# A change to a kernel

A Trainium2 kernel in raw Bass. Each change is traced through the code before it is run; then its result is given, and at the end why.

## The inputs

From the reference program:

~~~python
kernel_name = 'mk_conv_seq_d1_conv_nhwc96_r2_b53883'
~~~

The reference program's inputs, by name, type and shape:

~~~text
x: float32 [4, 128, 128, 48]
L0_conv_norm1_g: float32 [48]
L0_conv_norm1_b: float32 [48]
L0_conv_qkv_w: float32 [48, 144]
L0_conv_qkv_b: float32 [144]
L0_conv_proj_w: float32 [48, 48]
L0_conv_proj_b: float32 [48]
L0_conv_rel_bias_table: float32 [225, 3]
L0_conv_norm2_g: float32 [48]
L0_conv_norm2_b: float32 [48]
L0_conv_fc1_w: float32 [48, 192]
L0_conv_fc1_b: float32 [192]
L0_conv_fc2_w: float32 [192, 48]
L0_conv_fc2_b: float32 [48]
~~~

## The kernel

This version passes the check below. Parts that the changes do not touch are left out, as marked.

~~~python
from contextlib import ExitStack
import numpy as np
import concourse.bass as bass
from concourse import mybir
from concourse.alu_op_type import AluOpType as ALU
F32 = mybir.dt.float32
F32R = mybir.dt.float32r
ACT = mybir.ActivationFunctionType
AX = mybir.AxisListType
IMAGES, H, W, C = 4, 128, 128, 48
WIN = 8
TOK = WIN * WIN
HEADS = 3
HD = C // HEADS
HID = 4 * C
SCALE = HD ** -0.5
EPS = 1e-5
STRIPES = IMAGES * H // WIN
BATCHES = STRIPES // 2
QUADS = 8
HALF = 4
C2 = 2 * C
ROW = 2 * WIN * C
REL = 2 * WIN - 1
TABLE = REL * REL
CHUNKS = 2 * HID // 128
MIX = 2 * 2 * HD + 2
V_BUFS = 4
HIGH, LOW = 0, 1
PARTS = ((HIGH, LOW), (LOW, HIGH), (HIGH, HIGH))
GROUPS = 2 * WIN
def swin_block(nc, x, n1g, n1b, qkvw, qkvb, projw, projb, table, n2g, n2b, w1, b1, w2, b2, out):
    with ExitStack() as ctx:
        def sb(name, shape, dtype=F32):
            return ctx.enter_context(nc.sbuf_tensor(name, shape, dtype))
        def ps(name):
            return ctx.enter_context(nc.psum_tensor(name, [128, 512], F32))
        def sem(name):
            return ctx.enter_context(nc.semaphore(name))
# ... lines 40 to 49 left out
        centred = sb("centred", [128, GROUPS, C])
        normed = sb("normed", [128, WIN, C2])
        tokens_t = sb("tokens_t", [C2 + 1, QUADS, 2 * TOK])
        tokens_r = sb("tokens_r", [C2 + 1, 2, QUADS, 2 * TOK], F32R)
        q_blocks = sb("q_blocks", [C2, 2, 2, 2, TOK])
        k_blocks = sb("k_blocks", [C2, 2, 2, HEADS, TOK])
        v_blocks = sb("v_blocks", [128, V_BUFS, HEADS, MIX])
        row_top = sb("row_top", [128, 2, 2 * HEADS])
        lowered = sb("lowered", [128, 2, HEADS, TOK])
        probs = sb("probs", [128, HEADS, 2, TOK])
        probs_t = sb("probs_t", [128, HEADS, 128])
        inv_sum = sb("inv_sum", [128, HEADS, 2])
        heads = sb("heads", [128, 2, 2, HEADS, HD])
        heads_t = sb("heads_t", [C2 + 1, WIN, QUADS * 2 * WIN])
        tokens2_t = sb("tokens2_t", [C2 + 1, 2, 2, HALF * 128], F32R)
        hidden = sb("hidden", [128, 2, CHUNKS, HALF * 128])
        wqkv = sb("wqkv", [C2 + 1, 3 * C2])
        wqk_r = sb("wqk_r", [C2 + 1, 2, 2 * C2], F32R)
# ... lines 68 to 71 left out
        wproj_in = sb("wproj_in", [C2, C])
        wfc1_r = sb("wfc1_r", [C2 + 1, 2, 2 * HID], F32R)
        wfc2 = sb("wfc2", [128, CHUNKS, C2])
        fc2_bias = sb("fc2_bias", [128, C])
        gains = sb("gains", [C2, 2])
# ... lines 77 to 83 left out
        pos = sb("pos", [128, 2, HEADS * TOK], F32R)
        ident = sb("ident", [128, 128])
        flip = sb("flip", [128, 2, TOK])
        flip_r = sb("flip_r", [128, 2 * TOK], F32R)
        row_mask = sb("row_mask", [C2, HEADS, 2])
        q_mask = sb("q_mask", [C2, 2])
        turn_ps = ps("turn_ps")
        q_ps = ps("q_ps")
        kv_ps = ps("kv_ps")
# ... lines 93 to 96 left out
        fc1_ps = [q_ps, kv_ps, probs_t_ps]
        fc2_ps = scores_ps
        zeroed = sem("zeroed")
        weights_in = sem("weights_in")
        weights_ok = sem("weights_ok")
# ... lines 102 to 123 left out
        lowered_ok = sem("lowered_ok")
        probs_ok = sem("probs_ok")
        probs_turned = sem("probs_turned")
        first_t_ok = sem("first_t_ok")
        probs_t_ok = sem("probs_t_ok")
        mixed_mm = sem("mixed_mm")
        inv_ok = sem("inv_ok")
        heads_ok = sem("heads_ok")
# ... lines 132 to 134 left out
        x2_ok = sem("x2_ok")
        stats2_ok = sem("stats2_ok")
        normed2_ok = sem("normed2_ok")
        biased2_ok = sem("biased2_ok")
        small2_step = sem("small2_step")
        turned2 = sem("turned2")
        tokens2_high = sem("tokens2_high")
        tokens2_t_ok = sem("tokens2_t_ok")
        fc1_mm = sem("fc1_mm")
        hidden_ok = sem("hidden_ok")
        fc2_mm = sem("fc2_mm")
        out_ok = sem("out_ok")
        stored = sem("stored")
        N_WEIGHT_DMAS = 29
        SMALL_STEPS = 10
        def wait(eng, semaphore, count):
            if not (isinstance(count, int) and count <= 0):
                eng.wait_ge(semaphore, count)
        def batches(eng, body):
            body(0, True, False)
            with eng.Fori(1, BATCHES - 1) as n:
                body(n, False, False)
            body(BATCHES - 1, False, True)
        def x2_batch(n):
            return x2[:, bass.ds(n * ROW, ROW)].rearrange("p (a j c) -> p a j c", a=2, j=WIN)
        def x2_half(n, half):
            return x2_batch(n)[:, :, HALF * half:HALF * half + HALF, :].rearrange("p a j c -> p j a c")
        def broadcast(ap, axis, count):
            shape = list(ap.shape)
            shape.insert(axis, count)
            return ap.unsqueeze(axis).to_broadcast(shape)
        def token_view(tokens, half):
            view = tokens.rearrange("c k (ai j) -> c j (k ai)", j=WIN)
            return view[:, HALF * half:HALF * half + HALF, :]
        def tokens_rest(eng, n, half):
            wait(eng, tokens_high, 2 * n + 1 + half)
            return eng.tensor_tensor(
                token_view(tokens_r[0:C2, LOW, :, :], half), token_view(tokens_t[0:C2, :, :], half),
                token_view(tokens_r[0:C2, HIGH, :, :], half).bitcast(F32), ALU.subtract)
        block = ctx.enter_context(nc.Block())
        @block.sync
        def _(sp):
            def load_front(n):
                for k in range(QUADS):
                    sp.dma_start(x_in[2 * WIN * k:2 * WIN * k + 2 * WIN, :],
                                 x_front[2 * n + k // HALF, k % HALF]).then_inc(x_loaded, 16)
            load_front(0)
            sp.wait_ge(zeroed, 1)
            count = 0
            def load(dst, src):
                nonlocal count
                sp.dma_start(dst, src).then_inc(weights_in, 16)
                count += 1
            def row(v):
                return v.rearrange("(o n) -> o n", o=1)
            def column(v):
                return v.rearrange("(n o) -> n o", o=1)
            def load_twice(dst, src):
                for b in range(2):
                    load(dst[C * b:C * b + C, :], src)
            for m, (gain, shift) in enumerate(((n1g, n1b), (n2g, n2b))):
                load_twice(gains[:, m:m + 1], column(gain))
                load(shifts[0:C, m, C2:C2 + 1], column(shift))
            load_twice(wqkv_in[:, :], qkvw)
            load_twice(wfc1_in[:, :], w1)
            load_twice(wproj_in[:, :], projw)
            load(bias_row[C2:C2 + 1, 0:3 * C], row(qkvb))
            load(bias_row[C2:C2 + 1, 3 * C:3 * C + HID], row(b1))
            for pi in range(WIN):
                load(pos_in[WIN * pi:WIN * pi + WIN, :, :], bass.AP(
                    table.tensor, REL * pi, [[1, WIN], [TABLE, HEADS], [1, REL * (WIN - 1) + WIN]]))
            for b in range(2):
                load(wproj[C2:C2 + 1, C * b:C * b + C], row(projb))
                at = HID * b
                while at < HID * (b + 1):
                    end = min(HID * (b + 1), (at // 128 + 1) * 128)
                    load(wfc2[at % 128:at % 128 + end - at, at // 128, C * b:C * b + C],
                         w2[at - HID * b:end - HID * b, :])
                    at = end
            load(fc2_bias[:, :], row(b2).to_broadcast([128, C]))
            assert count == N_WEIGHT_DMAS, count
            def body(n, first, last):
                if not last:
                    wait(sp, small_step, SMALL_STEPS * n + SMALL_STEPS - 1)
                    load_front(n + 1)
                wait(sp, x2_ok, 2 * n)
                for s in range(2):
                    for a in range(2):
                        sp.dma_start(x2[64 * s:64 * s + 64, bass.ds(n * ROW + a * (ROW // 2), ROW // 2)],
                                     x_back[2 * n + s, a]).then_inc(res_loaded, 16)
            batches(sp, body)
            with sp.Fori(0, BATCHES) as n:
                sp.wait_ge(out_ok, 2 * n + 2)
                for s in range(2):
                    for a in range(2):
                        sp.dma_start(out_back[2 * n + s, a],
                                     x2[64 * s:64 * s + 64, bass.ds(n * ROW + a * (ROW // 2), ROW // 2)]
                                     ).then_inc(stored, 16)
            sp.wait_ge(stored, 64 * BATCHES)
        def layer_norm(pool, n, source, step, stats_sem):
# ... lines 235 to 237 left out
            pool.wait_ge(stats_sem, n + 1)
            pool.tensor_tensor(total, mean_even, mean_odd, ALU.add).then_inc(step, 1)
            pool.tensor_tensor(gap, mean_even, mean_odd, ALU.subtract).then_inc(step, 1)
            pool.tensor_tensor(squares, sq_even, sq_odd, ALU.add).then_inc(step, 1)
            pool.wait_ge(step, done + 3)
            pool.tensor_tensor(gap2, gap, gap, ALU.mult).then_inc(step, 1)
            pool.tensor_scalar(mean, total, 0.5, None, ALU.mult).then_inc(step, 1)
            pool.tensor_scalar(scaled, squares, 1.0 / C, EPS, ALU.mult, ALU.add).then_inc(step, 1)
            pool.wait_ge(step, done + 6)
            pool.tensor_tensor(quarter, gap2, fourth[:, :], ALU.mult).then_inc(step, 1)
            pool.wait_ge(step, done + 7)
            pool.tensor_tensor(variance, scaled, quarter, ALU.add).then_inc(step, 1)
            pool.tensor_tensor(centred[:, :, :], source, broadcast(mean, 2, C), ALU.subtract).then_inc(step, 1)
            pool.wait_ge(step, done + 8)
            pool.tensor_tensor(rstd[:, :], variance, minus_half[:, :], ALU.pow).then_inc(step, 1)
            pool.wait_ge(step, done + 10)
        def scale_half(pool, half):
            js = slice(HALF * half, HALF * half + HALF)
            return pool.tensor_tensor(
                normed[:, js, :].rearrange("p j (w c) -> p w j c", w=2),
                centred[:, :, :].rearrange("p (w j) c -> p w j c", w=2)[:, :, js, :],
                broadcast(rstd[:, :].rearrange("p (w j) -> p w j", w=2)[:, :, js], 3, C), ALU.mult)
        @block.gpsimd
        def _(pool):
            pool.memset(wfc2[:, :, :], 0.0)
            pool.memset(shifts[:, :, :], 0.0).then_inc(zeroed, 1)
            pool.memset(ident[:, :], 0.0)
            pool.memset(flip[:, :, :], 0.0)
            pool.memset(minus_half[:, :], -0.5)
            pool.memset(fourth[:, :], 0.25)
            pool.memset(window_mask[:, :], 1.0)
            pool.memset(row_mask[:, :, :], SCALE).then_inc(pool_step, 1)
            pool.wait_ge(pool_step, 1)
            pool.affine_select(out=ident[:, :], in_=ident[:, :], compare_op=ALU.not_equal, fill=1.0,
                               base=0, pattern=[[-1, 128]], channel_multiplier=1)
            pool.affine_select(out=flip[:, :, :], in_=flip[:, :, :], compare_op=ALU.not_equal, fill=1.0,
                               base=1 - TOK, pattern=[[0, 2], [1, TOK]], channel_multiplier=1)
            pool.affine_select(out=window_mask[:, :], in_=window_mask[:, :], compare_op=ALU.is_ge, fill=0.0,
                               base=0, pattern=[[-C, 2]], channel_multiplier=1)
            pool.affine_select(out=row_mask[:, :, :], in_=row_mask[:, :, :], compare_op=ALU.is_ge, fill=0.0,
                               base=0, pattern=[[-2 * HD, HEADS], [-HD, 2]], channel_multiplier=1).then_inc(pool_step, 1)
            pool.wait_ge(pool_step, 2)
            pool.affine_select(out=flip[:, :, :], in_=flip[:, :, :], compare_op=ALU.not_equal, fill=1.0,
                               base=1 - 2 * TOK, pattern=[[0, 2], [1, TOK]], channel_multiplier=1)
            pool.affine_select(out=window_mask[:, :], in_=window_mask[:, :], compare_op=ALU.is_ge, fill=0.0,
                               base=C - 1, pattern=[[C, 2]], channel_multiplier=-1)
            pool.affine_select(out=row_mask[:, :, :], in_=row_mask[:, :, :], compare_op=ALU.is_ge, fill=0.0,
                               base=HD - 1, pattern=[[2 * HD, HEADS], [HD, 2]], channel_multiplier=-1
                               ).then_inc(consts_made, 1)
            def norm_front(n):
                layer_norm(pool, n, x_in[:, :].rearrange("p (g c) -> p g c", c=C), small_step, stats_ok)
                for half in range(2):
                    wait(pool, turned, 2 * n - 1 + half)
                    scale_half(pool, half).then_inc(normed_ok, 1)
                tokens_rest(pool, n, 0).then_inc(tokens_low0, 1)
            norm_front(0)
            with pool.Fori(1, BATCHES) as n:
                norm_front(n)
            def norm_back(n):
                layer_norm(pool, n, x2_batch(n).rearrange("p a j c -> p (a j) c"), small2_step, stats2_ok)
                for half in range(2):
                    if isinstance(n, int) and n == 0:
                        pool.wait_ge(turned, 2 * BATCHES - 1 + half)
                    else:
                        pool.wait_ge(turned2, 2 * n - 1 + half)
                    scale_half(pool, half).then_inc(normed2_ok, 1)
            norm_back(0)
            with pool.Fori(1, BATCHES) as n:
                norm_back(n)
        @block.tensor
        def _(pe):
            def turn_tokens(half):
                bank = (turn_ps, q_ps)[half]
                for m in range(HALF):
                    mm = pe.transpose(bank[0:C2, 128 * m:128 * m + 128], normed[:, HALF * half + m, :], ident[:, :])
                mm.then_inc(turned, 1)
            def product(out, left, right):
                for i, (p, q) in enumerate(PARTS):
                    mm = pe.matmul(out, left(p), right(q), start=(i == 0), stop=(i == len(PARTS) - 1))
                return mm
            def project_v(k):
                for m in range(2):
                    pe.matmul(kv_ps[:, 256 + C2 * m:256 + C2 * m + C2], tokens_t[:, k + m, :], wqkv[:, 2 * C2:3 * C2],
                              start=True, stop=True)
            def project_qk(k):
                def tokens(part):
                    return tokens_r[:, part, k:k + 2, :].rearrange("p k t -> p (k t)")
                def weights(m):
                    return lambda part: wqk_r[:, part, C2 * m:C2 * m + C2]
                product(kv_ps[0:C2, 0:4 * TOK], weights(1), tokens).then_inc(kv_mm, 1)
                product(q_ps[0:C2, 0:4 * TOK], weights(0), tokens).then_inc(q_mm, 1)
            def scores(k):
                bank = scores_ps[k % 2]
                pe.matmul(bank[:, 0:2 * HEADS * TOK], flip_r[:, :], pos[:, :, :].rearrange("p a n -> p (a n)"),
                          start=True, stop=False, skip_group_check=True)
                for a in range(2):
                    at = HEADS * TOK * a
                    mm = pe.matmul(bank[:, at:at + HEADS * TOK], q_blocks[:, k % 2, a, :, :].rearrange("p b q -> p (b q)"),
                                   k_blocks[:, k % 2, a, :, :].rearrange("p h t -> p (h t)"),
                                   start=False, stop=True, skip_group_check=True)
                mm.then_inc(scores_mm, 1)
            def turn_probs():
                for h in range(HEADS):
                    mm = pe.transpose(probs_t_ps[:, 128 * h:128 * h + 128],
                                      probs[:, h, :, :].rearrange("p a t -> p (a t)"), ident[:, :])
                mm.then_inc(probs_turned, 1)
            def mix(g, k):
                wait(pe, first_t_ok, g + 1)
                for h in range(HEADS):
                    if h == 1:
                        wait(pe, probs_t_ok, g + 1)
                    mm = pe.matmul(mixed_ps[:, MIX * h:MIX * h + MIX], probs_t[:, h, :], v_blocks[:, k % V_BUFS, h, :],
                                   start=True, stop=True)
                mm.then_inc(mixed_mm, 1)
            def turn_heads(k):
                pe.transpose(heads_t_ps[0:C2, 0:128], heads[:, k % 2, :, :, :].rearrange("p a h d -> p (a h d)"),
                             ident[:, :]).then_inc(heads_turned, 1)
            def project_heads(half):
                bank = (turn_ps, heads_t_ps)[half]
                for m in range(HALF):
                    mm = pe.matmul(bank[:, C2 * m:C2 * m + C2], heads_t[:, HALF * half + m, :], wproj[:, :],
                                   start=True, stop=True)
                mm.then_inc(proj_mm, 1)
            def turn_heads_of(g, k):
                wait(pe, heads_ok, g + 1)
                wait(pe, heads_t_ok, g)
                turn_heads(k)
            def body(n, first, last):
                g0 = QUADS * n
                def turn_last_probs(k):
                    if not (first and k == 0):
                        wait(pe, probs_ok, g0 + k)
                        wait(pe, probs_t_ok, g0 + k - 1)
                        turn_probs()
                for k in range(QUADS):
                    if k % 2 == 0:
                        turn_last_probs(k)
                    wait(pe, q_ok, 4 * n + k // 2 + 1)
                    wait(pe, k_ok, g0 + k + 1)
                    wait(pe, lowered_ok, g0 + k - 1)
                    scores(k)
                    if k == 2 and not first:
                        wait(pe, heads_t_ok, g0)
                        project_heads(0)
                        project_heads(1)
                    if k == 3:
                        wait(pe, x2_ok, 2 * n)
                        turn_heads_of(g0, 0)
                    if k % 2 == 1:
                        ahead = not (last and k == QUADS - 1)
                        wait(pe, v_ok, 4 * n + k // 2 + 1)
                        if ahead:
                            if k == QUADS - 1:
                                wait(pe, tokens_whole, 2 * n + 4)
                            project_v((k + 1) % QUADS)
                        turn_last_probs(k)
                        if ahead:
                            if k == QUADS - 1:
                                wait(pe, tokens_low0, n + 2)
                                wait(pe, tokens_low1, n + 2)
                            project_qk((k + 1) % QUADS)
                    if k == 6 and not last:
                        wait(pe, normed_ok, 2 * n + 4)
                        turn_tokens(1)
                    if not (first and k < 2) and k != 2:
                        turn_heads_of(g0 + k - 2, k - 2)
                    if not (first and k == 0):
                        wait(pe, heads_ok, g0 + k - 1)
                        mix(g0 + k - 1, k - 1)
                    if k == 5 and not last:
                        wait(pe, normed_ok, 2 * n + 3)
                        turn_tokens(0)
            pe.wait_ge(consts_made, 1)
            pe.wait_ge(normed_ok, 2)
            turn_tokens(0)
            turn_tokens(1)
            pe.wait_ge(weights_in, 16 * (N_WEIGHT_DMAS))
            pe.matmul(probs_t_ps[0:C2 + 1, 0:3 * C], shifts[:, 0, :], wqkv_in[:, :], start=True, stop=True)
            pe.matmul(kv_ps[0:C2 + 1, 0:HID], shifts[:, 1, :], wfc1_in[:, :], start=True, stop=True).then_inc(bias_mm, 1)
            pe.wait_ge(weights_ok, 1)
            pe.wait_ge(tokens_whole, 2)
            project_v(0)
            pe.wait_ge(tokens_low0, 1)
            pe.wait_ge(tokens_low1, 1)
            project_qk(0)
            batches(pe, body)
            total = QUADS * BATCHES
            pe.wait_ge(probs_ok, total)
            pe.wait_ge(probs_t_ok, total - 1)
            turn_probs()
            turn_heads_of(total - 2, QUADS - 2)
            mix(total - 1, QUADS - 1)
            turn_heads_of(total - 1, QUADS - 1)
            pe.wait_ge(heads_t_ok, total)
            project_heads(0)
            project_heads(1)
            def turn_tokens2(half):
                for m in range(HALF):
                    mm = pe.transpose(turn_ps[0:C2, 128 * m:128 * m + 128], normed[:, HALF * half + m, :], ident[:, :])
                mm.then_inc(turned2, 1)
            def fc1(r, half):
                for chunk in range(CHUNKS):
                    wait(pe, hidden_ok, CHUNKS * (r - 1) + chunk + 1)
                    product(fc1_ps[chunk][:, :], lambda part: wfc1_r[:, part, 128 * chunk:128 * chunk + 128],
                            lambda part: tokens2_t[:, half, part, :]).then_inc(fc1_mm, 1)
            def fc2(half):
                for m in range(HALF):
                    out_m = fc2_ps[half][:, C2 * m:C2 * m + C2]
                    for chunk in range(CHUNKS):
                        mm = pe.matmul(out_m, hidden[:, half, chunk, 128 * m:128 * m + 128],
                                       wfc2[:, chunk, :], start=(chunk == 0), stop=(chunk == CHUNKS - 1))
                mm.then_inc(fc2_mm, 1)
            def back(n, first, last):
                for half in range(2):
                    r = 2 * n + half
                    wait(pe, tokens2_t_ok, r + 1)
                    fc1(r, half)
                    if not (last and half == 1):
                        wait(pe, normed2_ok, r + 2)
                        turn_tokens2(1 - half)
                    if not (first and half == 0):
                        wait(pe, hidden_ok, CHUNKS * r)
                        fc2(1 - half)
            pe.wait_ge(x2_ok, 2 * BATCHES)
            pe.wait_ge(normed2_ok, 1)
            turn_tokens2(0)
            batches(pe, back)
            pe.wait_ge(hidden_ok, CHUNKS * 2 * BATCHES)
            pe.wait_ge(out_ok, 2 * BATCHES - 2)
            fc2(1)
        @block.scalar
        def _(act):
            def tokens_out(half):
                source = (turn_ps, q_ps)[half][0:C2, :].rearrange("c (j t) -> c j t", j=HALF)
                act.activation(token_view(tokens_t[0:C2, :, :], half), source, ACT.Copy).then_inc(tokens_whole, 1)
                act.activation(token_view(tokens_r[0:C2, HIGH, :, :], half), source, ACT.Copy).then_inc(tokens_high, 1)
            def probs_t_out():
                source = probs_t_ps[:, 0:HEADS * 128].rearrange("p (h q) -> p h q", h=HEADS)
                act.activation(probs_t[:, 0:1, :], source[:, 0:1, :], ACT.Copy).then_inc(first_t_ok, 1)
                act.activation(probs_t[:, 1:HEADS, :], source[:, 1:HEADS, :], ACT.Copy).then_inc(probs_t_ok, 1)
            def k_out(k):
                for h in range(HEADS):
                    rows = slice(2 * HD * h, 2 * HD * h + 2 * HD)
                    at = 2 * TOK * (k % 2)
                    ins = act.activation(k_blocks[rows, k % 2, :, h, :],
                                         kv_ps[rows, at:at + 2 * TOK].rearrange("p (a t) -> p a t", a=2), ACT.Copy)
                ins.then_inc(k_ok, 1)
            def v_out(k):
                for m in range(2):
                    for a in range(2):
                        rows = slice(TOK * a, TOK * a + TOK)
                        dst = v_blocks[rows, (k + m) % V_BUFS, :, 0:MIX - 2].rearrange("p h (b a d) -> p b h a d", b=2, a=2)
                        at = 256 + C2 * m
                        ins = act.activation(dst[:, :, :, a, :],
                                             kv_ps[rows, at:at + C2].rearrange("p (b h d) -> p b h d", b=2, h=HEADS), ACT.Copy)
                ins.then_inc(v_ok, 1)
            def exp():
                act.activation(probs[:, :, :, :].rearrange("p h a t -> p a h t"), lowered[:, :, :, :],
                               ACT.Exp).then_inc(probs_ok, 1)
            def heads_out(k):
                act.activation(heads_t[0:C2, :, 2 * WIN * k:2 * WIN * k + 2 * WIN],
                               heads_t_ps[0:C2, 0:128].rearrange("c (bi j) -> c j bi", j=WIN), ACT.Copy
                               ).then_inc(heads_t_ok, 1)
            def heads_of(g, k):
                wait(act, heads_turned, g + 1)
                heads_out(k % QUADS)
            def body(n, first, last):
                g0 = QUADS * n
                for k in range(QUADS):
                    ahead = k % 2 == 1 and not (last and k == QUADS - 1)
                    if k == 3:
                        heads_of(g0, 0)
                    if not (first and k == 0):
                        wait(act, probs_turned, g0 + k)
                        probs_t_out()
                    if k == 6 and not last:
                        wait(act, turned, 2 * n + 4)
                        tokens_out(1)
                    if k % 2 == 0:
                        v_out(k)
                    if k in (0, 4) and not (first and k == 0):
                        heads_of(g0 + k - 2, k - 2)
                    wait(act, lowered_ok, g0 + k + 1)
                    exp()
                    if ahead:
                        wait(act, kv_mm, 4 * n + k // 2 + 2)
                        k_out(k + 1)
                    if (k % 2 == 1 or k == 6) and not (first and k < 2):
                        heads_of(g0 + k - 2, k - 2)
                    if ahead:
                        k_out(k + 2)
                    if k == 5 and not last:
                        wait(act, turned, 2 * n + 3)
                        wait(act, q_mm, 4 * n + 4)
                        tokens_out(0)
            act.wait_ge(blocks_zeroed, 1)
            for half in range(2):
                act.wait_ge(turned, half + 1)
                tokens_out(half)
            act.wait_ge(kv_mm, 1)
            k_out(0)
            k_out(1)
            batches(act, body)
            total = QUADS * BATCHES
            act.wait_ge(probs_turned, total)
            probs_t_out()
            heads_of(total - 2, QUADS - 2)
            heads_of(total - 1, QUADS - 1)
            def tokens2_out(half):
                act.activation(tokens2_t[0:C2, half, HIGH, :], turn_ps[0:C2, :], ACT.Copy).then_inc(tokens2_high, 1)
            def back(n, first, last):
                for half in range(2):
                    r = 2 * n + half
                    for chunk in range(CHUNKS):
                        wait(act, fc1_mm, CHUNKS * r + chunk + 1)
                        act.activation(hidden[:, half, chunk, :], fc1_ps[chunk][:, :], ACT.Gelu
                                       ).then_inc(hidden_ok, 1)
                    if not (last and half == 1):
                        wait(act, turned2, r + 2)
                        tokens2_out(1 - half)
            act.wait_ge(turned2, 1)
            tokens2_out(0)
            batches(act, back)
        @block.vector
        def _(dve):
            def take_stats(source, groups):
                for group in groups:
                    ins = dve.bn_stats(stats[:, group, :], source[:, group, :])
                return ins
            x_groups = x_in[:, :].rearrange("p (g c) -> p g c", c=C)
            def stats_back(n, part):
                return take_stats(x2_batch(n).rearrange("p a j c -> p (a j) c"), range(8 * part, 8 * part + 8))
            dve.wait_ge(x_loaded, 16 * QUADS)
            take_stats(x_groups, range(GROUPS)).then_inc(stats_ok, 1)
            dve.memset(tokens_t[C2:C2 + 1, :, :], 1.0)
            for part, value in ((HIGH, 1.0), (LOW, 0.0)):
                dve.memset(tokens_r[C2:C2 + 1, part, :, :].bitcast(F32), value)
                dve.memset(tokens2_t[C2:C2 + 1, :, part, :].bitcast(F32), value)
            dve.memset(heads_t[C2:C2 + 1, :, :], 1.0)
            dve.memset(k_blocks[:, :, :, :, :], 0.0)
# ... lines 578 to 585 left out
            dve.wait_ge(weights_in, 16 * (N_WEIGHT_DMAS))
            for part in range(2):
                wide = bass.AP(pos_in, 0, [[HEADS * (REL * (WIN - 1) + WIN), TOK], [REL * (WIN - 1) + WIN, HEADS],
                                           [REL, WIN], [1, WIN]])
                ins = dve.tensor_copy(pos_all[TOK * part:TOK * part + TOK, :, :, :], wide)
            dve.tensor_tensor(window_gains[:, :, :], broadcast(gains[:, :], 2, 2), broadcast(window_mask[:, :], 1, 2),
                              ALU.mult).then_inc(setup_dve, 1)
# ... lines 593 to 621 left out
            for a in range(2):
                dve.tensor_copy(pos[0:TOK, a, :], pos_high[0:TOK, :].bitcast(F32))
                dve.tensor_tensor(pos[TOK:2 * TOK, a, :], pos_flat[TOK:2 * TOK, :],
                                  pos_high[TOK:2 * TOK, :].bitcast(F32), ALU.subtract)
            dve.tensor_copy(wqk_r[:, HIGH, :], wqkv[:, 0:2 * C2])
            dve.tensor_copy(wfc1_r[:, HIGH, :], wfc1[:, :]).then_inc(setup_dve, 1)
            dve.wait_ge(setup_dve, 5)
            dve.tensor_tensor(wqk_r[:, LOW, :], wqkv[:, 0:2 * C2], wqk_r[:, HIGH, :].bitcast(F32), ALU.subtract)
            dve.tensor_tensor(wfc1_r[:, LOW, :], wfc1[:, :], wfc1_r[:, HIGH, :].bitcast(F32), ALU.subtract
                              ).then_inc(weights_ok, 1)
            def q_out():
                dve.tensor_tensor(
                    q_blocks[:, :, :, :, :].rearrange("p k a b q -> p (k a) b q"),
                    broadcast(q_ps[0:C2, 0:4 * TOK].rearrange("p (ka q) -> p ka q", q=TOK), 2, 2),
                    broadcast(broadcast(q_mask[:, :], 1, 4), 3, TOK), ALU.mult).then_inc(q_ok, 1)
            def lower(g, k):
                rows = scores_ps[k % 2][:, 0:2 * HEADS * TOK].rearrange("p (r t) -> p r t", t=TOK)
                dve.tensor_reduce(row_top[:, k % 2, :], rows, AX.X, ALU.max).then_inc(max_ok, 1)
                dve.wait_ge(max_ok, g + 1)
                wait(dve, probs_ok, g)
                dve.tensor_tensor(lowered[:, :, :, :].rearrange("p a h t -> p (a h) t"), rows,
                                  broadcast(row_top[:, k % 2, :], 2, TOK), ALU.subtract).then_inc(lowered_ok, 1)
            def normalise(g, k):
                mixed = mixed_ps[:, 0:HEADS * MIX].rearrange("p (h m) -> p h m", h=HEADS)
                dve.reciprocal(inv_sum[:, :, :], mixed[:, :, MIX - 2:MIX]).then_inc(inv_ok, 1)
                dve.wait_ge(inv_ok, g + 1)
                for b in range(2):
                    rows = slice(TOK * b, TOK * b + TOK)
                    own = mixed[rows, :, 2 * HD * b:2 * HD * b + 2 * HD].rearrange("p h (a d) -> p h a d", a=2)
                    ins = dve.tensor_tensor(heads[rows, k % 2, :, :, :].rearrange("p a h d -> p h a d"), own,
                                            broadcast(inv_sum[rows, :, :], 3, HD), ALU.mult)
                ins.then_inc(heads_ok, 1)
            def add_proj(n, half):
                tokens = x2_half(n, half)
                bank = (turn_ps, heads_t_ps)[half]
                dve.tensor_tensor(tokens, bank[:, 0:HALF * C2].rearrange("p (j a c) -> p j a c", j=HALF, a=2),
                                  tokens, ALU.add).then_inc(x2_ok, 1)
            def stats_front(n, part):
                if part == 0:
                    wait(dve, small_step, SMALL_STEPS * (n - 1) + 3)
                    wait(dve, x_loaded, 16 * QUADS * (n + 1))
                ins = take_stats(x_groups, range(WIN * part, WIN * part + WIN))
                if part == 1:
                    ins.then_inc(stats_ok, 1)
            def body(n, first, last, more):
                g0 = QUADS * n
                for k in range(QUADS):
                    wait(dve, scores_mm, g0 + k + 1)
                    lower(g0 + k, k)
                    if k == 2 and not first:
                        dve.wait_ge(res_loaded, 64 * n)
                        for half in range(2):
                            dve.wait_ge(proj_mm, 2 * n - 1 + half)
                            add_proj(n - 1, half)
                    if k % 2 == 1 and not (last and k == QUADS - 1):
                        wait(dve, q_mm, 4 * n + k // 2 + 2)
                        q_out()
                    if not (first and k == 0):
                        wait(dve, mixed_mm, g0 + k)
                        normalise(g0 + k - 1, k - 1)
                    if k == 6 and not last:
                        tokens_rest(dve, n + 1, 1).then_inc(tokens_low1, 1)
                    if last and k in (0, 4):
                        if k == 0:
                            dve.wait_ge(small_step, SMALL_STEPS * (BATCHES - 1) + 3)
                        else:
                            dve.wait_ge(small2_step, 3)
                        dve.wait_ge(x2_ok, 2 * (k // 4) + 2)
                        stats_back(k // 4, 0)
                        stats_back(k // 4, 1).then_inc(stats2_ok, 1)
                    if k == 0 and first:
                        stats_front(n + 1, 0)
                    if k == 1 and not last:
                        stats_front(n + 1, 1)
                    if k == QUADS - 1 and more:
                        stats_front(n + 2, 0)
            tokens_rest(dve, 0, 1).then_inc(tokens_low1, 1)
            dve.wait_ge(q_mm, 1)
            q_out()
            body(0, True, False, True)
            with dve.Fori(1, BATCHES - 2) as n:
                body(n, False, False, True)
            body(BATCHES - 2, False, False, False)
            body(BATCHES - 1, False, True, False)
            total = QUADS * BATCHES
            dve.wait_ge(mixed_mm, total)
            normalise(total - 1, QUADS - 1)
            dve.wait_ge(res_loaded, 64 * BATCHES)
            for half in range(2):
                dve.wait_ge(proj_mm, 2 * BATCHES - 1 + half)
                add_proj(BATCHES - 1, half)
            def tokens2_rest(half):
                dve.tensor_tensor(tokens2_t[0:C2, half, LOW, :], turn_ps[0:C2, :],
                                  tokens2_t[0:C2, half, HIGH, :].bitcast(F32), ALU.subtract).then_inc(tokens2_t_ok, 1)
            def add_mlp(n, half):
                tokens = x2_half(n, half)
                dve.tensor_tensor(tokens, fc2_ps[half][:, 0:HALF * C2].rearrange("p (j a c) -> p j a c", j=HALF, a=2),
                                  tokens, ALU.add).then_inc(out_ok, 1)
            def back(n, first, last, more):
                for half in range(2):
                    r = 2 * n + half
                    if half == 1 and more:
                        wait(dve, small2_step, SMALL_STEPS * (n + 1) + 3)
                        stats_back(n + 2, 0)
                        stats_back(n + 2, 1).then_inc(stats2_ok, 1)
                    if not (last and half == 1):
                        wait(dve, tokens2_high, r + 2)
                        tokens2_rest(1 - half)
                    if half == 0:
                        wait(dve, normed2_ok, 2 * n + 2)
                        residual = x2_batch(n).rearrange("p a j c -> p (a j) c")
                        dve.tensor_tensor(residual, residual, broadcast(fc2_bias[:, :], 1, GROUPS),
                                          ALU.add).then_inc(biased2_ok, 1)
                    if not (first and half == 0):
                        if half == 1:
                            wait(dve, biased2_ok, n + 1)
                        wait(dve, fc2_mm, r)
                        add_mlp(n if half else n - 1, 1 - half)
            dve.wait_ge(tokens2_high, 1)
            tokens2_rest(0)
            back(0, True, False, True)
            with dve.Fori(1, BATCHES - 2) as n:
                back(n, False, False, True)
            back(BATCHES - 2, False, False, False)
            back(BATCHES - 1, False, True, False)
            dve.wait_ge(fc2_mm, 2 * BATCHES)
            add_mlp(BATCHES - 1, 1)
_P = "L0_conv_"
_INS = ["x"] + [_P + n for n in ("norm1_g", "norm1_b", "qkv_w", "qkv_b", "proj_w", "proj_b", "rel_bias_table",
                                 "norm2_g", "norm2_b", "fc1_w", "fc1_b", "fc2_w", "fc2_b")]
def kernel(**inputs):
# ... lines 753 to 756 left out
    for name in _INS:
# ... lines 758 to 762 left out
        args.append(nc.dram_tensor(f"in_{name}", a.shape, mybir.dt.from_np(a.dtype), kind="ExternalInput").ap())
    args.append(nc.dram_tensor("out", (IMAGES, H, W, C), F32, kind="ExternalOutput").ap())
# ... lines 765 to 768 left out
~~~

## The check

Each version is built for the chip and then run in the instruction-level simulator with its race detector on. The run must end, and the outputs must be finite and agree with the reference within bounds. A version can fail by a data race, a semaphore race, a deadlock, NaN or inf, wrong values, a read of memory that it has not written, or a refusal by the build. The simulator fills memory that was never written with NaN and refuses most reads of bytes that still belong to an earlier tile.

## Change 1, to the kernel above

~~~diff
--- before.py
+++ after.py
@@ -56,7 +56,7 @@
         v_blocks = sb("v_blocks", [128, V_BUFS, HEADS, MIX])
         row_top = sb("row_top", [128, 2, 2 * HEADS])
         lowered = sb("lowered", [128, 2, HEADS, TOK])
-        probs = sb("probs", [128, HEADS, 2, TOK])
+        probs = sb("probs", [128, 2, HEADS, 2, TOK])
         probs_t = sb("probs_t", [128, HEADS, 128])
         inv_sum = sb("inv_sum", [128, HEADS, 2])
         heads = sb("heads", [128, 2, 2, HEADS, HD])
@@ -336,10 +336,10 @@
                                    k_blocks[:, k % 2, a, :, :].rearrange("p h t -> p (h t)"),
                                    start=False, stop=True, skip_group_check=True)
                 mm.then_inc(scores_mm, 1)
-            def turn_probs():
+            def turn_probs(k):
                 for h in range(HEADS):
                     mm = pe.transpose(probs_t_ps[:, 128 * h:128 * h + 128],
-                                      probs[:, h, :, :].rearrange("p a t -> p (a t)"), ident[:, :])
+                                      probs[:, k % 2, h, :, :].rearrange("p a t -> p (a t)"), ident[:, :])
                 mm.then_inc(probs_turned, 1)
             def mix(g, k):
                 wait(pe, first_t_ok, g + 1)
@@ -362,27 +362,39 @@
                 wait(pe, heads_ok, g + 1)
                 wait(pe, heads_t_ok, g)
                 turn_heads(k)
+            def turn_tokens2(half):
+                for m in range(HALF):
+                    mm = pe.transpose(turn_ps[0:C2, 128 * m:128 * m + 128], normed[:, HALF * half + m, :], ident[:, :])
+                mm.then_inc(turned2, 1)
+            def fc1_chunk(r, half, chunk):
+                wait(pe, hidden_ok, CHUNKS * (r - 1) + chunk + 1)
+                product(fc1_ps[chunk][:, :], lambda part: wfc1_r[:, part, 128 * chunk:128 * chunk + 128],
+                        lambda part: tokens2_t[:, half, part, :]).then_inc(fc1_mm, 1)
+            def fc2(half):
+                for m in range(HALF):
+                    out_m = fc2_ps[half][:, C2 * m:C2 * m + C2]
+                    for chunk in range(CHUNKS):
+                        mm = pe.matmul(out_m, hidden[:, half, chunk, 128 * m:128 * m + 128],
+                                       wfc2[:, chunk, :], start=(chunk == 0), stop=(chunk == CHUNKS - 1))
+                mm.then_inc(fc2_mm, 1)
             def body(n, first, last):
                 g0 = QUADS * n
-                def turn_last_probs(k):
-                    if not (first and k == 0):
-                        wait(pe, probs_ok, g0 + k)
-                        wait(pe, probs_t_ok, g0 + k - 1)
-                        turn_probs()
+                def turn_older_probs(k):
+                    if not (first and k < 2):
+                        wait(pe, probs_ok, g0 + k - 1)
+                        wait(pe, probs_t_ok, g0 + k - 2)
+                        turn_probs(k)
                 for k in range(QUADS):
                     if k % 2 == 0:
-                        turn_last_probs(k)
+                        turn_older_probs(k)
                     wait(pe, q_ok, 4 * n + k // 2 + 1)
                     wait(pe, k_ok, g0 + k + 1)
                     wait(pe, lowered_ok, g0 + k - 1)
                     scores(k)
-                    if k == 2 and not first:
+                    if k == 3 and not first:
                         wait(pe, heads_t_ok, g0)
                         project_heads(0)
                         project_heads(1)
-                    if k == 3:
-                        wait(pe, x2_ok, 2 * n)
-                        turn_heads_of(g0, 0)
                     if k % 2 == 1:
                         ahead = not (last and k == QUADS - 1)
                         wait(pe, v_ok, 4 * n + k // 2 + 1)
@@ -390,7 +402,7 @@
                             if k == QUADS - 1:
                                 wait(pe, tokens_whole, 2 * n + 4)
                             project_v((k + 1) % QUADS)
-                        turn_last_probs(k)
+                        turn_older_probs(k)
                         if ahead:
                             if k == QUADS - 1:
                                 wait(pe, tokens_low0, n + 2)
@@ -399,14 +411,23 @@
                     if k == 6 and not last:
                         wait(pe, normed_ok, 2 * n + 4)
                         turn_tokens(1)
-                    if not (first and k < 2) and k != 2:
-                        turn_heads_of(g0 + k - 2, k - 2)
-                    if not (first and k == 0):
-                        wait(pe, heads_ok, g0 + k - 1)
-                        mix(g0 + k - 1, k - 1)
+                    if not (first and k < 3):
+                        if k == 3:
+                            wait(pe, x2_ok, 2 * n)
+                        turn_heads_of(g0 + k - 3, k - 3)
+                    if not (first and k < 2):
+                        wait(pe, heads_ok, g0 + k - 2)
+                        mix(g0 + k - 2, k - 2)
                     if k == 5 and not last:
                         wait(pe, normed_ok, 2 * n + 3)
                         turn_tokens(0)
+                    if k == 5 and last:
+                        wait(pe, normed2_ok, 1)
+                        turn_tokens2(0)
+                    if k == QUADS - 1 and last:
+                        wait(pe, tokens2_t_ok, 1)
+                        fc1_chunk(0, 0, 0)
+                        fc1_chunk(0, 0, 1)
             pe.wait_ge(consts_made, 1)
             pe.wait_ge(normed_ok, 2)
             turn_tokens(0)
@@ -422,36 +443,26 @@
             project_qk(0)
             batches(pe, body)
             total = QUADS * BATCHES
-            pe.wait_ge(probs_ok, total)
-            pe.wait_ge(probs_t_ok, total - 1)
-            turn_probs()
-            turn_heads_of(total - 2, QUADS - 2)
-            mix(total - 1, QUADS - 1)
+            for k in (QUADS - 2, QUADS - 1):
+                g = total - QUADS + k
+                pe.wait_ge(probs_ok, g + 1)
+                pe.wait_ge(probs_t_ok, g)
+                turn_probs(k)
+                turn_heads_of(g - 1, k - 1)
+                pe.wait_ge(heads_ok, g)
+                mix(g, k)
+            fc1_chunk(0, 0, CHUNKS - 1)
             turn_heads_of(total - 1, QUADS - 1)
             pe.wait_ge(heads_t_ok, total)
             project_heads(0)
             project_heads(1)
-            def turn_tokens2(half):
-                for m in range(HALF):
-                    mm = pe.transpose(turn_ps[0:C2, 128 * m:128 * m + 128], normed[:, HALF * half + m, :], ident[:, :])
-                mm.then_inc(turned2, 1)
-            def fc1(r, half):
-                for chunk in range(CHUNKS):
-                    wait(pe, hidden_ok, CHUNKS * (r - 1) + chunk + 1)
-                    product(fc1_ps[chunk][:, :], lambda part: wfc1_r[:, part, 128 * chunk:128 * chunk + 128],
-                            lambda part: tokens2_t[:, half, part, :]).then_inc(fc1_mm, 1)
-            def fc2(half):
-                for m in range(HALF):
-                    out_m = fc2_ps[half][:, C2 * m:C2 * m + C2]
-                    for chunk in range(CHUNKS):
-                        mm = pe.matmul(out_m, hidden[:, half, chunk, 128 * m:128 * m + 128],
-                                       wfc2[:, chunk, :], start=(chunk == 0), stop=(chunk == CHUNKS - 1))
-                mm.then_inc(fc2_mm, 1)
             def back(n, first, last):
                 for half in range(2):
                     r = 2 * n + half
-                    wait(pe, tokens2_t_ok, r + 1)
-                    fc1(r, half)
+                    if not (first and half == 0):
+                        wait(pe, tokens2_t_ok, r + 1)
+                        for chunk in range(CHUNKS):
+                            fc1_chunk(r, half, chunk)
                     if not (last and half == 1):
                         wait(pe, normed2_ok, r + 2)
                         turn_tokens2(1 - half)
@@ -459,8 +470,6 @@
                         wait(pe, hidden_ok, CHUNKS * r)
                         fc2(1 - half)
             pe.wait_ge(x2_ok, 2 * BATCHES)
-            pe.wait_ge(normed2_ok, 1)
-            turn_tokens2(0)
             batches(pe, back)
             pe.wait_ge(hidden_ok, CHUNKS * 2 * BATCHES)
             pe.wait_ge(out_ok, 2 * BATCHES - 2)
@@ -491,9 +500,11 @@
                         ins = act.activation(dst[:, :, :, a, :],
                                              kv_ps[rows, at:at + C2].rearrange("p (b h d) -> p b h d", b=2, h=HEADS), ACT.Copy)
                 ins.then_inc(v_ok, 1)
-            def exp():
-                act.activation(probs[:, :, :, :].rearrange("p h a t -> p a h t"), lowered[:, :, :, :],
+            def exp(k):
+                act.activation(probs[:, k % 2, :, :, :].rearrange("p h a t -> p a h t"), lowered[:, :, :, :],
                                ACT.Exp).then_inc(probs_ok, 1)
+            def tokens2_out(half):
+                act.activation(tokens2_t[0:C2, half, HIGH, :], turn_ps[0:C2, :], ACT.Copy).then_inc(tokens2_high, 1)
             def heads_out(k):
                 act.activation(heads_t[0:C2, :, 2 * WIN * k:2 * WIN * k + 2 * WIN],
                                heads_t_ps[0:C2, 0:128].rearrange("c (bi j) -> c j bi", j=WIN), ACT.Copy
@@ -505,27 +516,28 @@
                 g0 = QUADS * n
                 for k in range(QUADS):
                     ahead = k % 2 == 1 and not (last and k == QUADS - 1)
-                    if k == 3:
-                        heads_of(g0, 0)
-                    if not (first and k == 0):
-                        wait(act, probs_turned, g0 + k)
+                    if not (first and k < 2):
+                        wait(act, probs_turned, g0 + k - 1)
                         probs_t_out()
                     if k == 6 and not last:
                         wait(act, turned, 2 * n + 4)
                         tokens_out(1)
                     if k % 2 == 0:
                         v_out(k)
-                    if k in (0, 4) and not (first and k == 0):
-                        heads_of(g0 + k - 2, k - 2)
-                    wait(act, lowered_ok, g0 + k + 1)
-                    exp()
+                        if not (first and k < 3):
+                            heads_of(g0 + k - 3, k - 3)
                     if ahead:
                         wait(act, kv_mm, 4 * n + k // 2 + 2)
                         k_out(k + 1)
-                    if (k % 2 == 1 or k == 6) and not (first and k < 2):
-                        heads_of(g0 + k - 2, k - 2)
+                    wait(act, lowered_ok, g0 + k + 1)
+                    exp(k)
+                    if k % 2 == 1 and not (first and k < 3):
+                        heads_of(g0 + k - 3, k - 3)
                     if ahead:
                         k_out(k + 2)
+                    if k == 5 and last:
+                        wait(act, turned2, 1)
+                        tokens2_out(0)
                     if k == 5 and not last:
                         wait(act, turned, 2 * n + 3)
                         wait(act, q_mm, 4 * n + 4)
@@ -539,12 +551,12 @@
             k_out(1)
             batches(act, body)
             total = QUADS * BATCHES
-            act.wait_ge(probs_turned, total)
-            probs_t_out()
-            heads_of(total - 2, QUADS - 2)
+            for k in (QUADS - 2, QUADS - 1):
+                g = total - QUADS + k
+                act.wait_ge(probs_turned, g + 1)
+                probs_t_out()
+                heads_of(g - 1, k - 1)
             heads_of(total - 1, QUADS - 1)
-            def tokens2_out(half):
-                act.activation(tokens2_t[0:C2, half, HIGH, :], turn_ps[0:C2, :], ACT.Copy).then_inc(tokens2_high, 1)
             def back(n, first, last):
                 for half in range(2):
                     r = 2 * n + half
@@ -555,8 +567,6 @@
                     if not (last and half == 1):
                         wait(act, turned2, r + 2)
                         tokens2_out(1 - half)
-            act.wait_ge(turned2, 1)
-            tokens2_out(0)
             batches(act, back)
         @block.vector
         def _(dve):
@@ -651,6 +661,9 @@
                     ins = dve.tensor_tensor(heads[rows, k % 2, :, :, :].rearrange("p a h d -> p h a d"), own,
                                             broadcast(inv_sum[rows, :, :], 3, HD), ALU.mult)
                 ins.then_inc(heads_ok, 1)
+            def tokens2_rest(half):
+                dve.tensor_tensor(tokens2_t[0:C2, half, LOW, :], turn_ps[0:C2, :],
+                                  tokens2_t[0:C2, half, HIGH, :].bitcast(F32), ALU.subtract).then_inc(tokens2_t_ok, 1)
             def add_proj(n, half):
                 tokens = x2_half(n, half)
                 bank = (turn_ps, heads_t_ps)[half]
@@ -668,7 +681,7 @@
                 for k in range(QUADS):
                     wait(dve, scores_mm, g0 + k + 1)
                     lower(g0 + k, k)
-                    if k == 2 and not first:
+                    if k == 3 and not first:
                         dve.wait_ge(res_loaded, 64 * n)
                         for half in range(2):
                             dve.wait_ge(proj_mm, 2 * n - 1 + half)
@@ -676,9 +689,12 @@
                     if k % 2 == 1 and not (last and k == QUADS - 1):
                         wait(dve, q_mm, 4 * n + k // 2 + 2)
                         q_out()
-                    if not (first and k == 0):
-                        wait(dve, mixed_mm, g0 + k)
-                        normalise(g0 + k - 1, k - 1)
+                    if not (first and k < 2):
+                        wait(dve, mixed_mm, g0 + k - 1)
+                        normalise(g0 + k - 2, k - 2)
+                    if k == 5 and last:
+                        wait(dve, tokens2_high, 1)
+                        tokens2_rest(0)
                     if k == 6 and not last:
                         tokens_rest(dve, n + 1, 1).then_inc(tokens_low1, 1)
                     if last and k in (0, 4):
@@ -704,15 +720,17 @@
             body(BATCHES - 2, False, False, False)
             body(BATCHES - 1, False, True, False)
             total = QUADS * BATCHES
-            dve.wait_ge(mixed_mm, total)
-            normalise(total - 1, QUADS - 1)
+            for k in (QUADS - 2, QUADS - 1):
+                g = total - QUADS + k
+                dve.wait_ge(mixed_mm, g + 1)
+                normalise(g, k)
+            dve.wait_ge(small2_step, SMALL_STEPS + 3)
+            stats_back(2, 0)
+            stats_back(2, 1).then_inc(stats2_ok, 1)
             dve.wait_ge(res_loaded, 64 * BATCHES)
             for half in range(2):
                 dve.wait_ge(proj_mm, 2 * BATCHES - 1 + half)
                 add_proj(BATCHES - 1, half)
-            def tokens2_rest(half):
-                dve.tensor_tensor(tokens2_t[0:C2, half, LOW, :], turn_ps[0:C2, :],
-                                  tokens2_t[0:C2, half, HIGH, :].bitcast(F32), ALU.subtract).then_inc(tokens2_t_ok, 1)
             def add_mlp(n, half):
                 tokens = x2_half(n, half)
                 dve.tensor_tensor(tokens, fc2_ps[half][:, 0:HALF * C2].rearrange("p (j a c) -> p j a c", j=HALF, a=2),
@@ -720,7 +738,7 @@
             def back(n, first, last, more):
                 for half in range(2):
                     r = 2 * n + half
-                    if half == 1 and more:
+                    if half == 1 and more and not first:
                         wait(dve, small2_step, SMALL_STEPS * (n + 1) + 3)
                         stats_back(n + 2, 0)
                         stats_back(n + 2, 1).then_inc(stats2_ok, 1)
@@ -737,8 +755,6 @@
                             wait(dve, biased2_ok, n + 1)
                         wait(dve, fc2_mm, r)
                         add_mlp(n if half else n - 1, 1 - half)
-            dve.wait_ge(tokens2_high, 1)
-            tokens2_rest(0)
             back(0, True, False, True)
             with dve.Fori(1, BATCHES - 2) as n:
                 back(n, False, False, True)
~~~

### Trace

1. Hunks in order.
 - `probs` gains a leading dimension of 2, and `turn_probs(k)` reads `probs[:, k % 2]`.
 - PE: `turn_tokens2`, `fc1_chunk` and `fc2` move above `body`. `turn_older_probs` turns g-2 instead of g-1. `project_heads` moves from k=2 to k=3, `turn_heads_of` goes to g-3 and `mix` to g-2. In the last batch k=5 adds `turn_tokens2(0)` (turn_ps), and k=7 adds fc1 chunks 0 and 1 (q_ps, kv_ps).
 - PE tail: a two-trip loop, with fc1 chunk 2 (probs_t_ps) after it. `back` skips fc1 for r=0.
 - ACT: `exp(k)` writes a slot, `probs_t_out` is one step older, `heads_of` goes to g-3, `k_out(k + 1)` moves before `exp`, `tokens2_out(0)` moves to k=5 of the last batch, and there is a new tail.
 - DVE: `add_proj` moves to k=3, `normalise` to g-2, `tokens2_rest(0)` to last k=5, and `stats_back(2)` to before the final `add_proj`.

2. Numbers: STRIPES=64, BATCHES=32, CHUNKS=3, last g0=248, total=256. Growth is 1536 bytes per partition. The printed buffers come to about 170 KB, of which x2 is 98304 bytes, against about 208 KiB usable. The hidden setup buffers would need tens of KB to matter.

3. Are the `probs` slots safe? `exp(g)` writes slot g%2, last read by turn(g-2). ACT first waits `probs_turned, g0 + k - 1`, which is g-1, so turns 0..g-2 are complete. At g=2 the value is 1: turn(0) is done. PE turns g-2 after `probs_ok, g0 + k - 1`, so exp(g-2) is done, and k and k-2 have the same parity. `probs_t_ok` ≥ g-2 means copy g-3 has left probs_t_ps. Closed.

4. Can ACT overwrite `probs_t` while mix(g-3) reads it? Turn(g-2) is issued in PE trip k, and mix(g-3) in trip k-1. The Trainium skill's TensorE page states that MATMULs complete in program order, so `probs_turned` ≥ g-1 covers mix(g-3).

5. V_BUFS=4 with deeper mixing: `v_out(k)` at even k refills slots of g-4 and g-3. At k=4 it refills slots 0 and 1. ACT has `probs_turned` ≥ 3 by then, i.e. turn(2) at the start of PE trip 4, behind mix(1) of trip 3. At k=0 of a middle batch slots 0 and 1 held quads 4 and 5; mix(g0-3) was in the earlier trip. The slot index for k=-2 is -2%4=2=6%4. The four buffers are just enough.

6. Moved `k_out(k + 1)`: it overwrites the even half of `k_blocks`, read by scores(k-1), now before the `lowered_ok` wait. The line above it, `wait(act, kv_mm, 4 * n + k // 2 + 2)`, is met by project_qk(k+1), issued after scores(k). That orders it. `k_out(k + 2)` overwrites the half scores(k) read and still follows the `lowered_ok` wait.

7. Does that earlier kv_mm wait cycle? ACT at odd k has not run exp(k). PE reaches project_qk needing `probs_ok` ≥ g-1, `probs_t_ok` ≥ g-2, `v_ok`, and at k=3 `heads_t_ok` ≥ g0, given by `heads_of(g0-1)` at ACT k=2. None needs exp(k). At k=7 it needs `tokens_low1`, from DVE trip 6. That trip needs mix(4) in PE trip 6 and tokens_high 2n+4 from ACT trip 6. All lie upstream.

8. Even-k `heads_of(g-3)` also precedes `exp`. It needs turn_heads(g-3) in PE trip k, which needs `heads_ok` ≥ g-2 from DVE trip k-1 and `heads_t_ok` ≥ g-3 from ACT trip k-1. Of `lowered_ok`, PE's scores(k) needs g-1 only. No cycle.

9. Mixed and heads: mix(g-2) waits `heads_ok` ≥ g-2, so normalise(g-3) has read mixed_ps and used inv_sum. Normalise(g-2) refills the heads slot of g-4. It waits `mixed_mm` ≥ g-1, behind turn_heads(g-4) of PE trip k-1.

10. project_heads at k=3: `heads_t_ok` ≥ g0 means that heads_t holds the old batch and heads_t_ps has been read. heads_out(0) of the new batch follows turn_heads(g0), issued after project_heads. `wait(pe, x2_ok, 2 * n)` protects heads_t_ps and later turn_ps. DVE's add_proj comes after lower(3), which needs exp(2), already possible. SP's residual load waits x2_ok 2n, after DVE's `res_loaded` 64n wait was satisfied; the counts remain unambiguous.

11. Last-batch `turn_tokens2(0)` at k=5 needs normed2_ok 1. Pool's norm_back(0) needs stats2_ok 1 (DVE last k=0) and turned ≥63, both already produced in earlier steps. PE's reads of old normed half 0 are covered by turned 63. turn_ps was freed by x2_ok 62 at k=3. ACT then waits turned2 1 and DVE waits tokens2_high 1, each after its k=5 pipeline work. PE's mix(3) is issued before the turn. No circle.

12. fc1 chunks at k=7 overwrite q_ps and kv_ps. The last q_out is covered by `q_ok` ≥ 128. The kv readers k_out(7) and v_out(6) are covered by `k_ok` ≥ 256 and `v_ok` ≥ 128 in trip 7. Neither project_v nor project_qk runs again, since `ahead` is false. `tokens2_t_ok` 1 orders the operands, and the hidden_ok thresholds -2 and -1 are skipped.

13. Chunk 2 in probs_t_ps: the preceding mix(255,7) waits `probs_t_ok` 256 before h=1, so ACT has read the bank. The final project_heads(0) rewrites turn_ps only after tokens2_t_ok 1, when both readers are done.

14. Tail counts. PE k=6: probs_ok 255, probs_t_ok 254, turn_heads 253 with heads_ok 254 (DVE trip 7), heads_t_ok 253 (ACT trip 7), mix(254). k=7: turn_heads 254, mix(255). ACT drains 254 and 255, with heads 253, 254, 255. DVE normalises 254 and 255. Every index appears once.

15. Early stats_back(2): small2_step ≥13 shows that norm_back(1) consumed the stats. That norm needs stats2_ok 2 from DVE k=4, not add_proj(31), so it cannot circle. Batch 2 of x2 is final. `not first` removes the duplicate, and back(1) continues with batch 3. Setup lines of layer_norm are left out; the verdict does not use them.

16. `back(0)`: with r=0 fc1 already issued, fc1_mm is 3 for ACT's first waits, then `turn_tokens2(1)` waits normed2_ok 2 after x2_ok 64 released turn_ps. fc2(0) uses scores_ps, whose final reader is covered by probs_ok 256. Later trips keep their old counts.

17. Forecast: no fault found. The riskiest new access is fc1 into kv_ps and q_ps inside the last attention batch, closed by the `k_ok`, `v_ok` and `q_ok` waits of trip 7. Next is the moved `k_out`, closed by `kv_mm`. The change is expected to pass.

Verdict before the run: it passes the check (chance of passing: 90 in 100).

### Result

The version passed the check.

## Why change 1 passed

A near version deadlocked:

~~~text
DeadlockException: Deadlock detected!
simulate(): machine quiescent with 42 timeline(s) still parked — deadlock:
  core 0 I-1112: parked on SemWait { wait: SyncWait { sync_type: semaphore, id: 102, ant_name: Some("weights_ok"), wait_mode: sem_ge_imm, wait_value: Some(2), wait_reg: None }, receive_overhead_ns: 29 }
  core 0 I-1725: parked on SemWait { wait: SyncWait { sync_type: semaphore, id: 127, ant_name: Some("probs_turned"), wait_mode: sem_ge_imm, wait_value: Some(255), wait_reg: None }, receive_overhead_ns: 8 }
[cut]
~~~

From that version to this one:

~~~diff
--- before.py
+++ after.py
@@ -427,5 +427,4 @@
                     if k == QUADS - 1 and last:
                         wait(pe, tokens2_t_ok, 1)
-                        wait(pe, weights_ok, 2)
                         fc1_chunk(0, 0, 0)
                         fc1_chunk(0, 0, 1)
~~~

The sensitive place is the new block at k = 7 of the last batch. There PE waits `wait(pe, tokens2_t_ok, 1)` and issues fc1 chunks 0 and 1 before the tail loop turns the last two probability blocks. Any wait there must be reachable without that tail.

`tokens2_t_ok` reaches 1 from `tokens2_rest(0)` at DVE k = 5. `wfc1_r` needs nothing new. The single printed increment of `weights_ok` sits on the last `wfc1_r` LOW subtraction, and `pe.wait_ge(weights_ok, 1)` before `project_v(0)` already covers it.

The near version adds `wait(pe, weights_ok, 2)` there. Setup runs once, so the count stays at 1. I-1112 is parked on value 2, which is that line. Trip 7 has turned g = 248 + 7 - 2 = 253, so `probs_turned` is 254. I-1725, parked on 255, is the first tail wait of ACT, g + 1 with g = 254. The other parked entries are cut.

The rule comes from the code and the message: a semaphore wait must not exceed the increments that can arrive before it. Setup lines 593 to 621 are left out, but the message shows that 2 was never reached. In the kernel before the change, fc1 ran after the same `weights_ok` 1 wait.

The trace in hindsight. Steps 11, 12 and 14 decided it: producers for the k = 7 waits, free banks, and matching tail counts. Step 14's ACT drain begins with g = 254, whose wait value g + 1 is the 255 of the message.

Step 12 has "`tokens2_t_ok` 1 orders the operands", of which `tokens2_t` is one. The other operand, `wfc1_r`, is already ordered by `pe.wait_ge(weights_ok, 1)`, which no step names.

Step 2 counts `x2`, whose declaration is left out, and guesses the size of the hidden buffers; the pass settles that the build finds space. The other counts hold on recount: 128, 256 and 128 in step 12, 63 in step 11, 13 in step 15. The pass also settles the cycle doubts of steps 7 and 8 in the simulator. A chip was not run.

To carry over. When work of a later phase is moved ahead of a pipeline's tail, count for every wait placed before it how many increments can arrive by then, and find for each operand, weights included, the earlier wait that already covers its writer.
